# A change to a kernel

A Trainium2 kernel in raw Bass. Each change is traced through the code before it is run; then its result is given, and at the end why.

## The inputs

The reference program's inputs, by name, type and shape:

~~~text
x: float32 [10000, 768]
src: int32 [12500]
dst: int32 [12500]
L0_gnn_norm_g: float32 [768]
L0_gnn_norm_b: float32 [768]
L0_gnn_W1: float32 [768, 768]
L0_gnn_a_src1: float32 [4, 192]
L0_gnn_a_dst1: float32 [4, 192]
L0_gnn_b1: float32 [768]
L0_gnn_W2: float32 [768, 192]
L0_gnn_a_src2: float32 [2, 96]
L0_gnn_a_dst2: float32 [2, 96]
L0_gnn_b2: float32 [192]
L0_gnn_Wu: float32 [960, 768]
L0_gnn_bu: float32 [768]
L1_gnn_W_fc: float32 [64, 64]
L1_gnn_attn_l: float32 [12, 64]
L1_gnn_attn_r: float32 [12, 64]
L1_gnn_W_res: float32 [64, 64]
L2_gnn_W: float32 [768, 768]
L2_gnn_b: float32 [768]
L3_gnn_W1: float32 [768, 768]
L3_gnn_b1: float32 [768]
L3_gnn_W2: float32 [768, 768]
L3_gnn_b2: float32 [768]
~~~

## The kernel

This version passes the check below. Parts that the changes do not touch are left out, as marked.

~~~python
import concourse.bass as bass
from concourse import mybir
from concourse.alu_op_type import AluOpType as ALU
from contextlib import ExitStack
F32 = mybir.dt.float32
F32R = mybir.dt.float32r
BF16 = mybir.dt.bfloat16
I32 = mybir.dt.int32
ACT = mybir.ActivationFunctionType
AX = mybir.AxisListType
P = 128
N = 10000
E = 12500
D = 768
NT = (N + P - 1) // P
LAST_ROWS = N - (NT - 1) * P
GROUP = 4
NC = -(-E // (P * GROUP)) * GROUP
# ... lines 19 to 21 left out
EP, EC = 125, 100
FAR = 20000
# ... lines 24 to 26 left out
KC = D // P
HALF = D // 2
H_MAX = 12
AGG_W = D + H_MAX
# ... lines 31 to 33 left out
SC = SG * GROUP
# ... lines 35 to 43 stand in the diff
    def __init__(self, sem, per):
        self.sem, self.per = sem, per
# ... lines 46 to 49 left out
    def link(self, eng, ins):
        self.n += 1
        ins.then_inc(self.sem, 1)
        eng.wait_ge(self.sem, self.base + self.n)
# ... lines 54 to 59 left out
    def sem(name):
        held.append(nc.alloc_semaphore(prefix + name))
        return held[-1]
# ... lines 63 to 96 left out
def build(nc, a, out):
    dram = lambda name, shape, dt=F32: nc.dram_tensor(name, shape, dt, kind="Internal").ap()
    packed = dram("packed", ((NC + 2) * P, 2))
    agg = dram("agg", (N, AGG_W))
    h1 = dram("h1", (N, C1))
    sc1 = dram("sc1", (N, 10))
    h2 = dram("h2", (N, HX))
    out2 = dram("out2", (N, 192))
    u = dram("u", (N, CU))
# ... lines 106 to 111 stand in the diff
        def sb(name, shape, dt=F32):
            return ctx.enter_context(nc.sbuf_tensor(name, shape, dt))
        g = {
# ... lines 115 to 122 left out
            "one_i": sb("one_i", [P, NT], I32), "sq": sb("sq", [P, NT]),
# ... lines 124 to 126 left out
            "cont_f": sb("cont_f", [NC, P]), "cont_b": sb("cont_b", [NC, P]),
# ... lines 128 to 134 stand in the diff
            g["rows_x"] = mid_sb("rows_x", [P, SC, D + 25])
# ... lines 136 to 151 left out
    def to(self, t):
        while self.t < t:
            self.step(self.t)
            self.t += 1
def rest_groups(eng, g, body):
    total = eng.value_load(g["total_i"][0:1, 0:1], min_val=0, max_val=E)
    with eng.If(total > SG * GROUP * P):
        with eng.Fori(0, (NG - SG) // 2) as k:
# ... lines 160 to 166 stand in the diff
        def overlay(name, *makers):
# ... lines 168 to 174 left out
        sem = semaphores(nc, ctx, "fr_")
# ... lines 176 to 183 left out
        scrap = sb("scrap", [P, 1])
        const = sb("const", [P, C1])
# ... lines 186 to 190 left out
        (w1_hi, w1_lo), (ring, kept_rows, stage) = overlay(
            "a",
            lambda s: (s("w1_hi", [P, KC, C1], F32R), s("w1_lo", [P, KC, C1], F32R)),
            lambda s: (lambda r: (r[:, 0:GROUP * 2 * C1].rearrange("p (c k f) -> p c k f", c=GROUP, k=2),
                                  r[:, 0:SC * 2 * HX].rearrange("p (c k f) -> p c k f", c=SC, k=2),
                                  s("stage", [P, GROUP, 2, HX])))(s("rows", [P, SC * 2 * HX])))
# ... lines 197 to 203 stand in the diff
            return s("w1t", [96, 8, D]), s("w2x", [96, 8, HB]), s("att2", [96, 2, 192]), early
# ... lines 205 to 217 left out
        def late_tiles(s):
            return {n: s(n, shape, dt) for n, shape, dt in (
# ... lines 220 to 244 stand in the diff
        pa = ctx.enter_context(nc.psum_tensor("fr_pa", [P, 512], F32))
        pb = ctx.enter_context(nc.psum_tensor("fr_pb", [P, 512], F32))
        HALF1 = C1 // 2
# ... lines 248 to 250 left out
        built, turned, hi_done, split_done = sem("built"), sem("turned"), sem("hi_done"), sem("split_done")
# ... lines 252 to 259 stand in the diff
                                                                  sem("wu_rounded"), sem("wu_ready"))
        up_made, up_const = sem("up_made"), sem("up_const")
        edges_in, consts, pads, padded, counted, offset, ranks = (sem("edges_in"), sem("consts"), sem("pads"), sem("padded"),
                                                                  sem("counted"), sem("offset"), sem("ranks"))
        packs, slots, hots, hist, deg_done, deg_root, node_done, sc_stored = (
            sem("packs"), sem("slots"), sem("hots"), sem("hist"), sem("deg_done"), sem("deg_root"), sem("node_done"), sem("sc_stored"))
# ... lines 266 to 268 left out
        counted2, offset2, ranked2, turned2, ranks2, slots2, packs2 = (sem("counted2"), sem("offset2"), sem("ranked2"), sem("turned2"),
# ... lines 270 to 276 stand in the diff
                self.scored, self.up, self.edges, self.edges_up = sem(tag + "scored"), sem(tag + "up"), sem(tag + "edges"), sem(tag + "edges_up")
# ... lines 278 to 292 left out
        @block.sync
# ... lines 294 to 311 stand in the diff
                    sp.wait_ge(built if t - UNROLL < NT else turned, t - UNROLL + 1)
                sp.dma_start(ins[0:n, slot, :], tile_rows(a["x"], tile_of(t))).then_inc(loaded[slot], 16)
            def store(t):
                slot, n = t % UNROLL, rows_of(tile_of(t))
                if t < NT:
                    sp.wait_ge(out_ready, 2 * t + 2)
                    sp.dma_start(tile_rows(h1, t), outs[0:n, slot, :]).then_inc(stored[slot], 16)
# ... lines 319 to 363 left out
            sp.wait_ge(packs, 16 * EC)
            sp.dma_start(pt["sd_r"][:, :, :], packed[P:P + NC * P, :].rearrange("(c j) w -> c j w", j=P)).then_inc(reloaded, 16)
            sp.dma_start(pt["prv"][:, :], packed.rearrange("(c j) w -> c j w", j=P)[0:NC, P - 1, 1:2],
                         allow_slow_non_contiguous=True).then_inc(reloaded, 16)
            sp.dma_start(pt["nxt"][:, :], packed.rearrange("(c j) w -> c j w", j=P)[2:NC + 2, 0, 1:2],
                         allow_slow_non_contiguous=True).then_inc(reloaded, 16)
# ... lines 370 to 375 stand in the diff
            sp.dma_start(pt["nxt"][:, :], packed2.rearrange("(c j) w -> c j w", j=P)[2:NC + 2, 0, 1:2],
# ... lines 377 to 383 left out
        def _(pool):
# ... lines 385 to 401 left out
                                    fill=1.0, base=-(P - 1), pattern=[[0, 1]], channel_multiplier=1).then_inc(consts, 1)
# ... lines 403 to 408 stand in the diff
            pool.wait_ge(padded, 16)
            pool.wait_ge(ranks, 1)
            bound = pool.to_reg((NC + 2) * P - 1)
            def place(first, turn):
                if first:
                    pool.wait_ge(packs, turn * (16 * GROUP))
                nc.gpsimd.tensor_copy(pt["ix4"][:, :], pt["rank_i"][:, bass.ds(turn * GROUP, GROUP)]).then_inc(slots, 1)
# ... lines 416 to 418 left out
                for j in range(GROUP):
                    nc.gpsimd.indirect_dma_start(packed, bass.IndirectOffsetOnAxis(ap=pt["ix4"][:, j:j + 1], axis=0),
                                                 pt["rec4"][:, j, :], None, bounds_check=bound,
                                                 oob_is_err=False).then_inc(packs, 16)
            place(False, 0)
            with pool.Fori(1, EC // GROUP) as i:
# ... lines 425 to 443 stand in the diff
                nc.gpsimd.indirect_dma_start(dest, None, table, bass.IndirectOffsetOnAxis(ap=index, axis=0),
                                             bounds_check=N - 1, oob_is_err=False).then_inc(done, inc)
# ... lines 446 to 481 left out
            def put(l, c, table, wide):
                pool.wait_ge(l.kept, c + 1)
                nc.gpsimd.indirect_dma_start(table, bass.IndirectOffsetOnAxis(ap=g["put_i"][:, c:c + 1], axis=0),
                                             gt["sums"][:, c % GROUP, 0:wide], None,
                                             bounds_check=N - 1, oob_is_err=False).then_inc(l.put[c % GROUP], 16)
            def sum_rest(l, table, rows, into, wide):
                def body(r):
# ... lines 489 to 494 left out
                    for j in range(GROUP):
                        pool.wait_ge(l.r_kept, r * GROUP + (j + 1))
                        take_wait(nc, g, gt["scr"][:, 3 + j:4 + j])
                        nc.gpsimd.indirect_dma_start(into, bass.IndirectOffsetOnAxis(ap=gt["ixr"][:, 2, j:j + 1], axis=0),
                                                     gt["sums"][:, j, 0:wide], None,
                                                     bounds_check=N - 1, oob_is_err=False).then_inc(l.r_put, 16)
# ... lines 501 to 529 left out
        def _(dve):
            v, n = nc.vector, [0]
            def link(made):
                n[0] += 1
                made.then_inc(dve_self, 1)
                dve.wait_ge(dve_self, n[0])
# ... lines 536 to 538 left out
            link(v.tensor_copy(pt["rec"][:, :, 0], pt["s_i"][:, :]))
            link(v.tensor_copy(pt["rec"][:, :, 1], pt["d_i"][:, :]))
            link(v.tensor_tensor(pt["diff"][:, :], pt["rec"][:, :, 0], pt["rec"][:, :, 1], ALU.not_equal))
            link(v.tensor_tensor(pt["same"][:, :], pt["rec"][:, :, 0], pt["rec"][:, :, 1], ALU.is_equal))
            v.tensor_tensor_scan(pt["rank"][:, :], pt["diff"][:, :], pt["zero"][:, :], 0.0, ALU.add, ALU.add).then_inc(counted, 1)
            link(v.tensor_scalar(pt["hi_i"][:, :], pt["d_i"][:, :], 7, None, ALU.arith_shift_right))
            link(v.tensor_scalar(pt["lo_i"][:, :], pt["d_i"][:, :], P - 1, None, ALU.bitwise_and))
            link(v.tensor_copy(pt["hi_f"][:, :], pt["hi_i"][:, :]))
            link(v.tensor_copy(pt["lo_f"][:, :], pt["lo_i"][:, :]))
            dve.wait_ge(offset, 1)
            link(v.tensor_scalar(pt["rank"][:, :], pt["rank"][:, :], pb[0:EP, 0:1], float(P - 1 - FAR), ALU.add, ALU.add))
            link(v.tensor_tensor(pt["rank"][:, :], pt["rank"][:, :], pt["diff"][:, :], ALU.mult))
# ... lines 551 to 584 stand in the diff
                if t >= 2:
# ... lines 586 to 612 left out
            def step(t):
# ... lines 614 to 618 left out
                if t < T:
# ... lines 620 to 641 stand in the diff
            dve.wait_ge(hist, EC // HC)
            v.tensor_scalar(pt["deg"][:, :], pa[:, 0:NT], 1.0, None, ALU.add).then_inc(deg_done, 1)
            link(v.tensor_copy(g["own"][:, :], pa[:, NT:2 * NT]))
            link(v.tensor_scalar(g["own1"][:, :], g["own"][:, :], 1.0, None, ALU.add))
            link(v.tensor_scalar(g["has_own"][:, :], g["own"][:, :], 1.0, None, ALU.min))
            link(v.tensor_tensor(g["has_in"][:, :], pt["deg"][:, :], g["own1"][:, :], ALU.subtract))
            link(v.tensor_scalar(g["has_in"][:, :], g["has_in"][:, :], 1.0, None, ALU.min))
# ... lines 649 to 665 stand in the diff
            link(v.tensor_copy(sc_o[:, :, 8], g["own"][:, :]))
# ... lines 667 to 675 left out
            link(v.tensor_copy(pt["dst_c"][:, :], pb[:, 128:128 + NC]))
# ... lines 677 to 715 left out
            link(v.tensor_scalar(pt["tmp_c"][:, :], pt["dst_c"][:, :], -float(FAR), None, ALU.add))
            link(v.tensor_tensor(pt["tmp_c"][:, :], pt["tmp_c"][:, :], g["last_c"][:, :], ALU.mult))
            link(v.tensor_scalar(pt["tmp_c"][:, :], pt["tmp_c"][:, :], float(FAR), None, ALU.add))
            v.tensor_copy(g["put_i"][:, :], pt["tmp_c"][:, :]).then_inc(lists_done, 1)
# ... lines 720 to 729 left out
            link(v.tensor_tensor_scan(pt["rank2"][:, :], multi[:, :], pt["c2f"][:, :], 0.0, ALU.add, ALU.add))
            v.tensor_copy(pt["tot2"][:, :], pt["rank2"][:, P - 1:P]).then_inc(counted2, 1)
            link(v.tensor_copy(pt["rec2"][:, :, 0], g["src_i"][:, 0:NC]))
            link(v.tensor_copy(pt["rec2"][:, :, 1], pt["dst_c"][:, :]))
            bg.to(AT_R2 + 1)
            dve.wait_ge(offset2, 1)
            link(v.tensor_scalar(pt["rank2"][:, :], pt["rank2"][:, :], pb[0:NC, 0:1], float(P - 1 - FAR), ALU.add, ALU.add))
            link(v.tensor_tensor(pt["rank2"][:, :], pt["rank2"][:, :], multi[:, :], ALU.mult))
            link(v.tensor_copy(g["total2_i"][:, :], pb[:, 1:2]))
# ... lines 739 to 744 stand in the diff
            vb = pt["vb"]
            for r in range(3):
                bg.to(AT_V + 2 * r + 1)
                dve.wait_ge(v_made, r + 1)
                v.tensor_copy(vb[:, :, :].rearrange("p k c -> p (k c)")[:, 512 * r:512 * r + 512], pa[:, :]).then_inc(v_read, 1)
# ... lines 750 to 754 left out
                link(v.tensor_tensor(wu[:, s, s * P:(s + 1) * P], wu[:, s, s * P:(s + 1) * P], g["ident"][:, :], ALU.add))
# ... lines 756 to 770 left out
            for s in range(KC):
                bg.to(AT_LO + s + 1)
                dve.wait_ge(wu_rounded, s + 1)
                v.tensor_tensor(wu_lo[:, s, :], wu[:, s, :], wu_hi[:, s, :].bitcast(F32), ALU.subtract).then_inc(wu_ready, 1)
# ... lines 775 to 777 left out
            v.memset(scrap[:, :], 0.0).then_inc(up_made, 1)
            bg.to(AT_L2)
            dve.wait_ge(reloaded2, 48)
# ... lines 781 to 786 stand in the diff
            link(v.tensor_copy(pt["s2b"][:, 0:P - 1], pt["s2f"][:, 1:P]))
            link(v.tensor_tensor(pt["c2f"][:, :], dst, pt["prv"][:, :].to_broadcast([NC, P]), ALU.is_equal))
# ... lines 789 to 803 left out
            link(v.tensor_tensor(pt["tmp_c"][:, :], pt["tmp_c"][:, :], pb[:, 400:400 + NC], ALU.mult))
            link(v.tensor_scalar(pt["tmp_c"][:, :], pt["tmp_c"][:, :], float(FAR), None, ALU.add))
# ... lines 806 to 947 left out
# ... lines 948 to 966 stand in the diff
                nc.scalar.activation(root[:, s2, :], mv[:, s2, 1:2], ACT.Sqrt, bias=g["eps"][:, 0:1]).then_inc(rooted, 1)
            def normalise(t):
# ... lines 969 to 971 left out
                if t >= 2:
                    act.wait_ge(turned, t - 1)
# ... lines 974 to 980 left out
            def copy_out(t):
# ... lines 982 to 984 left out
                nc.scalar.activation(outs[:, slot, :].rearrange("p (a f) -> p a f", a=2), prods[t % 2][:, :, 0:HALF1],
                                     ACT.Copy).then_inc(prod_read, 1)
            def step(t):
# ... lines 988 to 991 left out
# ... lines 992 to 997 stand in the diff
            nc.scalar.activation(g["sq"][:, :], pt["deg"][:, :], ACT.Sqrt).then_inc(deg_root, 1)
            for s in range(KC):
                bg.to(AT_LO + s)
                act.wait_ge(wu_made, 1)
                nc.scalar.activation(wu_hi[:, s, :], pt["wu"][:, s, :], ACT.Copy).then_inc(wu_rounded, 1)
# ... lines 1003 to 1033 left out
        def _(pe):
            ident = g["ident"]
            pe.wait_ge(consts, 10)
            pe.wait_ge(counted, 1)
# ... lines 1038 to 1055 stand in the diff
                    for q in (2 * h, 2 * h + 1):
# ... lines 1057 to 1076 stand in the diff
                else:
# ... lines 1078 to 1100 left out
            def step(t):
                if t < T:
                    turn_over(t)
# ... lines 1104 to 1115 stand in the diff
            bg.to(AT_LISTS)
            pe.wait_ge(reloaded, 48)
            nc.tensor.transpose(pb[:, 0:NC], pt["sd_r"][:, :, 0], idn)
            nc.tensor.transpose(pb[:, 128:128 + NC], pt["sd_r"][:, :, 1], idn).then_inc(lists_up, 1)
# ... lines 1120 to 1125 left out
            nc.tensor.transpose(pb[:, 400:400 + NC], pt["is_last"][:, :], idn).then_inc(rows_up, 1)
# ... lines 1127 to 1129 left out
            nc.tensor.matmul(pb[0:NC, 0:1], pt["before"][0:NC, 0:NC], pt["tot2"][:, :], start=True, stop=True)
# ... lines 1131 to 1136 stand in the diff
                bg.to(AT_V + 2 * r)
# ... lines 1138 to 1151 left out
                made.then_inc(up_const, 1)
            bg.to(AT_L2)
            pe.wait_ge(up_made, 2)
# ... lines 1155 to 1160 stand in the diff
            nc.tensor.transpose(pb[:, 300:300 + NC], pt["end_r"][:, :], idn)
            nc.tensor.transpose(pb[:, 400:400 + NC], pt["is_last"][:, :], idn).then_inc(rows_up2, 1)
# ... lines 1163 to 1224 left out
def update_pass(nc, g, u, out2, x1, sc3):
    with ExitStack() as ctx:
        def sb(name, shape, dt=F32):
            return ctx.enter_context(nc.sbuf_tensor("up_" + name, shape, dt))
        sem = semaphores(nc, ctx, "up_")
# ... lines 1230 to 1233 left out
        part, scrap = sb("part", [P, 2, 24]), sb("scrap", [P, 1])
        stats, mv = sb("stats", [P, 2, 2, 6]), sb("mv", [P, 2, 2])
        root, rstd, shift = sb("root", [P, 2, 1]), sb("rstd", [P, 2, 1]), sb("shift", [P, 2, 1])
        turned_ps = ctx.enter_context(nc.psum_tensor("up_turned_ps", [P, 2, 512], F32))
        prods = [ctx.enter_context(nc.psum_tensor(f"up_prod{i}", [P, 2, 512], F32)) for i in range(2)]
# ... lines 1239 to 1242 left out
        padded, turned, copied, multiplied, prod_read = sem("padded"), sem("turned"), sem("copied"), sem("multiplied"), sem("prod_read")
# ... lines 1244 to 1350 left out
                    made = nc.tensor.transpose(turned_ps[:, slot % 2, k * P:(k + 1) * P], o2[:, slot, k * P:(k + 1) * P], g["ident"][:, :])
# ... lines 1352 to 1369 left out
def third_layer(nc, g, x1, sc3, agg):
# ... lines 1371 to 1373 left out
    with ExitStack() as ctx:
        def sb(name, shape, dt=F32):
            return ctx.enter_context(nc.sbuf_tensor("l1_" + name, shape, dt))
        sem = semaphores(nc, ctx, "l1_")
# ... lines 1378 to 1389 left out
        scrap = sb("scrap", [P, 1 + GROUP])
# ... lines 1391 to 1394 left out
        pa = ctx.enter_context(nc.psum_tensor("l1_pa", [P, 512], F32))
        pb = ctx.enter_context(nc.psum_tensor("l1_pb", [P, 512], F32))
# ... lines 1397 to 1421 left out
        ident = g["ident"]
# ... lines 1423 to 1466 left out
                nc.gpsimd.tensor_copy(ix[:, 2, :], g["put_i"][:, bass.ds(r * GROUP + SC, GROUP)]).then_inc(r_copied, 1)
# ... lines 1468 to 1480 left out
            def link(made):
                n[0] += 1
                made.then_inc(dve_self, 1)
                dve.wait_ge(dve_self, n[0])
# ... lines 1485 to 1757 left out
def multi_sum(nc, g, tag, table, weights, bias):
    with ExitStack() as ctx:
        def sb(name, shape, dt=F32):
            return ctx.enter_context(nc.sbuf_tensor(f"{tag}s_{name}", shape, dt))
        sem = semaphores(nc, ctx, f"{tag}s_")
        rows = sb("rows", [P, S2, D])
        scrap = sb("scrap", [P, 3])
# ... lines 1765 to 1767 left out
        w_st = sb("w_st", [P, KC, D])
# ... lines 1769 to 1879 left out
def heads_pass(nc, g, a, x1, agg, x2):
    H, F = 12, D
    with ExitStack() as ctx:
        def sb(name, shape, dt=F32):
            return ctx.enter_context(nc.sbuf_tensor("hds_" + name, shape, dt))
        sem = semaphores(nc, ctx, "hds_")
# ... lines 1886 to 1890 left out
        w_st = sb("w_st", [P, 2, P])
        stats, mv = sb("stats", [P, 2, 2, 6]), sb("mv", [P, 2, 2])
        root, rstd, shift = sb("root", [P, 2, 1]), sb("rstd", [P, 2, 1]), sb("shift", [P, 2, 1])
        scrap, scrap_p = sb("scrap", [P, 1]), sb("scrap_p", [P, 1])
        turned_ps = ctx.enter_context(nc.psum_tensor("hds_turned_ps", [P, 2 * KC, P], F32))
        prods = [ctx.enter_context(nc.psum_tensor(f"hds_prod{i}", [P, 2, 512], F32)) for i in range(2)]
# ... lines 1897 to 1901 left out
        turned, hi_done, multiplied, prod_read = sem("turned"), sem("hi_done"), sem("multiplied"), sem("prod_read")
# ... lines 1903 to 1957 left out
                v.scalar_tensor_tensor(own_w[:, slot % 2, :], more[:, slot, F:F + H], g["has_in"][:, bass.ds(t, 1)],
                                       g["has_own"][:, bass.ds(t, 1)].to_broadcast([P, H]), ALU.mult, ALU.add).then_inc(owned, 1)
# ... lines 1960 to 1962 left out
                v.scalar_tensor_tensor(x[:, s2, :], more[:, slot, 0:F], g["has_in"][:, bass.ds(t, 1)], x[:, s2, :],
                                       ALU.mult, ALU.add).then_inc(built, 1)
# ... lines 1965 to 2043 left out
                    nc.tensor.transpose(turned_ps[:, KC + s, :], row[:, slot, s * P:(s + 1) * P], g["ident"][:, :])
                pe.wait_ge(built, t + 1)
                for s in range(KC):
                    made = nc.tensor.transpose(turned_ps[:, s, :], x[:, slot % 2, s * P:(s + 1) * P], g["ident"][:, :])
# ... lines 2048 to 2065 left out
def conv_pass(nc, g, tag, table, out, res=None, last=False):
    with ExitStack() as ctx:
        def sb(name, shape, dt=F32):
            return ctx.enter_context(nc.sbuf_tensor(f"{tag}_{name}", shape, dt))
        sem = semaphores(nc, ctx, f"{tag}_")
# ... lines 2071 to 2080 left out
        scrap, scrap_p = sb("scrap", [P, 1]), sb("scrap_p", [P, 1])
        stats, mv = sb("stats", [P, 2, 2, 6]), sb("mv", [P, 2, 2])
        root, rstd, shift = sb("root", [P, 2, 1]), sb("rstd", [P, 2, 1]), sb("shift", [P, 2, 1])
        w_hi, w_lo, const = g["w_hi"], g["w_lo"], g["w_const"]
        turned_ps = ctx.enter_context(nc.psum_tensor(f"{tag}_turned_ps", [P, 8, P], F32))
        prods = [ctx.enter_context(nc.psum_tensor(f"{tag}_prod{i}", [P, 2, 512], F32)) for i in range(2)]
# ... lines 2087 to 2090 left out
        turned, hi_done, split_done = sem("turned"), sem("hi_done"), sem("split_done")
# ... lines 2092 to 2113 left out
                nc.gpsimd.tensor_copy(ix[:, slot:slot + 1], g["one_i"][:, bass.ds(t, 1)]).then_inc(indexed, 1)
# ... lines 2115 to 2126 left out
                v.scalar_tensor_tensor(x[:, s2, :], more[:, slot, :], g["has_in"][:, bass.ds(t, 1)], x[:, s2, :],
                                       ALU.mult, ALU.add).then_inc(built, 1)
# ... lines 2129 to 2233 left out
                    made = nc.tensor.transpose(turned_ps[:, s, :], x[:, slot % 2, s * P:(s + 1) * P], g["ident"][:, :])
# ... lines 2235 to 2269 left out
~~~

## The check

Each version is built for the chip and then run in the instruction-level simulator with its race detector on. The run must end, and the outputs must be finite and agree with the reference within bounds. A version can fail by a data race, a semaphore race, a deadlock, NaN or inf, wrong values, a read of memory that it has not written, or a refusal by the build. The simulator fills memory that was never written with NaN and refuses most reads of bytes that still belong to an earlier tile.

## Change 1, to the kernel above

~~~diff
--- before.py
+++ after.py
@@ -35,9 +35,9 @@
 HB, HX, HC = 198, 196, 10
 C1 = 4 * HB
 CU = D + 24
-AT_HIST, AT_NODE, AT_RELOAD, AT_LISTS = 4, 15, 26, 30
+AT_HIST, AT_NODE, AT_RELOAD, AT_LISTS = 4, 25, 29, 31
 AT_V, AT_LO, AT_OWN = 38, 60, 71
-AT_R2, AT_L2 = 35, 68
+AT_R2, AT_L2 = 36, 68
 AT_A, AT_B = 98, 138
 assert EP * EC == E and NT % UNROLL == 3
 class Count:
@@ -106,6 +106,7 @@
     x1 = dram("x1", (N, D + 25))
     sc3 = dram("sc3", (N, 25))
     packed2 = dram("packed2", ((NC + 2) * P, 2))
+    sources = dram("sources", (NT * P, 1))
     x2 = dram("x2", (2 * N, D))
     x3 = dram("x3", (2 * N, D))
     with ExitStack() as ctx:
@@ -128,7 +129,7 @@
             "row_f": sb("row_f", [H_MAX, NC]), "row_b": sb("row_b", [H_MAX, NC]),
             "w_up": sb("w_up", [P, 2, CU]), "v_sum": sb("v_sum", [P, 24]),
         }
-        first_layers(nc, g, a, packed, packed2, agg, h1, sc1, h2, out2, u, x2, x3)
+        first_layers(nc, g, a, packed, packed2, sources, agg, h1, sc1, h2, out2, u, x2, x3)
         with ExitStack() as mid:
             def mid_sb(name, shape, dt=F32):
                 return mid.enter_context(nc.sbuf_tensor(name, shape, dt))
@@ -160,7 +161,7 @@
             for j in (0, 1):
                 with eng.If(total > k * (2 * GROUP * P) + (SG + j) * GROUP * P):
                     body(k * 2 + j)
-def first_layers(nc, g, a, packed, packed2, agg, h1, sc1, h2, out2, u, x2, x3):
+def first_layers(nc, g, a, packed, packed2, sources, agg, h1, sc1, h2, out2, u, x2, x3):
     with ExitStack() as ctx:
         def sb(name, shape, dt=F32):
             return ctx.enter_context(nc.sbuf_tensor("fr_" + name, shape, dt))
@@ -197,7 +198,7 @@
         (w1, w_st), hots_, (wu_hi, wu_lo) = overlay(
             "b",
             lambda s: (s("w1", [P, KC, D]), s("w_st", [P, KC, C1])),
-            lambda s: {"lo_hot": s("lo_hot", [EP, 2, HC * P], BF16), "hi_hot": s("hi_hot", [EP, 2, HC * 4 * NT], BF16)},
+            lambda s: {"lo_hot": s("lo_hot", [EP, 2, HC * P], BF16), "hi_hot": s("hi_hot", [EP, 2, HC * 2 * NT], BF16)},
             lambda s: (s("wu_hi", [P, KC, CU], F32R), s("wu_lo", [P, KC, CU], F32R)))
         def setup_tiles(s):
             early = {n: s(n, [EP, EC], dt) for n, dt in (("s_i", I32), ("d_i", I32), ("hi_i", I32), ("lo_i", I32), ("zero", F32))}
@@ -220,25 +221,25 @@
                 ("wu", [P, KC, CU], F32), ("vb", [P, 2, D], F32), ("vx", [P, D], F32),
                 ("is_last", [NC, P], F32), ("end_r", [NC, P], F32), ("val", [NC, P], F32),
                 ("s2f", [NC, P], F32), ("s2b", [NC, P], F32), ("c2f", [NC, P], F32), ("c2b", [NC, P], F32), ("tot2", [NC, 1], F32),
-                ("rank2", [NC, P], F32), ("rec2", [P, NC, 2], F32), ("rank2_i", [P, NC], I32), ("ix2", [P, GROUP], I32),
+                ("rank2", [NC, P], F32), ("rec2", [P, NC, 2], F32), ("rank2_i", [P, NC], I32), ("ix2", [P, 2, GROUP], I32),
+                ("from_r", [P, NC], F32), ("fr2", [P, GROUP], F32),
                 ("rc2", [P, GROUP, 2], F32))}
         def prep_tiles(s):
             return {n: s(n, shape, dt) for n, shape, dt in (
-                ("hi_f", [EP, EC], F32), ("lo_f", [EP, EC], F32), ("src_hi", [EP, EC], F32), ("src_lo", [EP, EC], F32),
-                ("rec", [EP, EC, 2], F32),
+                ("hi_f", [EP, EC], F32), ("lo_f", [EP, EC], F32), ("rec", [EP, EC, 2], F32),
                 ("diff", [EP, EC], F32), ("same", [EP, EC], F32), ("rank", [EP, EC], F32),
                 ("rank_i", [EP, EC], I32), ("ix4", [EP, GROUP], I32), ("rec4", [EP, GROUP, 2], F32),
                 ("pad", [P, (NC + 2) * 2], F32),
                 ("dst_c", [P, NC], F32), ("sd_r", [NC, P, 2], F32), ("prv", [NC, 1], F32), ("nxt", [NC, 1], F32),
                 ("carry_r", [NC, 1], F32),
-                ("tmp_c", [P, NC], F32), ("deg", [P, NT], F32), ("node", [P, NT], F32), ("node_f", [P, NT], F32), ("one_f", [P, NT], F32), ("tmp_n", [P, NT], F32),
+                ("tmp_c", [P, NC], F32), ("deg", [P, NT], F32), ("node", [P, NT], F32), ("node_f", [P, NT], F32), ("one_r", [NT, P], F32),
                 ("all_f", [NC, 1], F32), ("all_b", [NC, 1], F32),
                 ("before", [P, P], F32), ("scr_p", [P, 8], F32))}
         (w1t, w2x, att2, early), pt, gt = overlay("c", setup_tiles, late_tiles, graph_tiles)
         pt.update(prep_tiles(sb))
         pt.update(early)
         pt.update(hots_)
-        b_col, g_col, b1_col = sb("b_col", [P, KC]), sb("g_col", [P, KC]), sb("b1_col", [96, 8])
+        b_col, g_col, b1_col, c_col = sb("b_col", [P, KC]), sb("g_col", [P, KC]), sb("b1_col", [96, 8]), sb("c_col", [96, 8])
         b2_col, w_fc, att_t = sb("b2_col", [P, 2]), sb("w_fc", [64, 64]), sb("att_t", [64, 2, 12])
         turned_ps = ctx.enter_context(nc.psum_tensor("fr_turned_ps", [P, 8, P], F32))
         prods = [ctx.enter_context(nc.psum_tensor(f"fr_prod{i}", [P, 2, 512], F32)) for i in range(2)]
@@ -252,8 +253,9 @@
         multiplied, prod_read, out_ready = sem("multiplied"), sem("prod_read"), sem("out_ready")
         spread, rooted, shifted = sem("spread"), sem("rooted"), sem("shifted")
         dve_self = sem("dve_self")
-        w1_in, w2_in, small_in, wu_in = sem("w1_in"), sem("w2_in"), sem("small_in"), sem("wu_in")
-        w1_turned, w1t_act, w1t_dve = sem("w1_turned"), sem("w1t_act"), sem("w1t_dve")
+        w1_in, w2_in, small_in, wu_in = [sem(f"w1_in{s}") for s in range(KC)], sem("w2_in"), sem("small_in"), sem("wu_in")
+        att1_in = sem("att1_in")
+        w1_turned, w1t_act, bias_ps, bias_read = sem("w1_turned"), sem("w1t_act"), sem("bias_ps"), sem("bias_read")
         w2_made, folded, st_act, st_dve = sem("w2_made"), sem("folded"), sem("st_act"), sem("st_dve")
         const_ps, const_read, w1_rounded, w1_ready = sem("const_ps"), sem("const_read"), sem("w1_rounded"), sem("w1_ready")
         up_zero, v_made, v_read, wu_made, wu_rounded, wu_ready = (sem("up_zero"), sem("v_made"), sem("v_read"), sem("wu_made"),
@@ -270,7 +272,7 @@
                                                                        sem("ranks2"), sem("slots2"), sem("packs2"))
         padded2, packs2_r, reloaded2, rows_done2, rows_up2, lists_up2 = (sem("padded2"), sem("packs2_r"), sem("reloaded2"),
                                                                          sem("rows_done2"), sem("rows_up2"), sem("lists_up2"))
-        placed2 = sem("placed2")
+        placed2, padded3, named, named_in, named_up = sem("placed2"), sem("padded3"), sem("named"), sem("named_in"), sem("named_up")
         class Layer:
             def __init__(self, tag):
                 self.zeroed, self.scores_in, self.fetched = sem(tag + "zeroed"), sem(tag + "scores_in"), sem(tag + "fetched")
@@ -294,18 +296,9 @@
         def _(sp):
             sp.dma_start(pt["s_i"][:, :], a["src"].rearrange("(p c) -> p c", p=EP)).then_inc(edges_in, 16)
             sp.dma_start(pt["d_i"][:, :], a["dst"].rearrange("(p c) -> p c", p=EP)).then_inc(edges_in, 16)
-            sp.dma_start(w1[:, :, :], a["L0_gnn_W1"].rearrange("(s p) c -> p s c", p=P)).then_inc(w1_in, 16)
             sp.dma_start(w2x[:, :, 0:192], a["L0_gnn_W2"].rearrange("(q p) c -> p q c", p=96)).then_inc(w2_in, 16)
-            sp.dma_start(att2[:, 0, :], a["L0_gnn_a_src2"].rearrange("h c -> (h c)").partition_broadcast(96)).then_inc(w2_in, 16)
-            sp.dma_start(att2[:, 1, :], a["L0_gnn_a_dst2"].rearrange("h c -> (h c)").partition_broadcast(96)).then_inc(w2_in, 16)
-            with nc.allow_non_contiguous_dma(reason="small transposed loads"):
-                for k, name in enumerate(("L0_gnn_a_src1", "L0_gnn_a_dst1")):
-                    for q in range(8):
-                        sp.dma_start(w2x[:, q, 196 + k:197 + k], a[name][q // 2, 96 * (q % 2):96 * (q % 2) + 96].rearrange("(p o) -> p o", o=1)
-                                     ).then_inc(w2_in, 16)
-                sp.dma_start(b_col[:, :], a["L0_gnn_norm_b"].rearrange("(s p) -> p s", p=P)).then_inc(small_in, 16)
-                sp.dma_start(g_col[:, :], a["L0_gnn_norm_g"].rearrange("(s p) -> p s", p=P)).then_inc(small_in, 16)
-                sp.dma_start(b1_col[:, :], a["L0_gnn_b1"].rearrange("(q p) -> p q", p=96)).then_inc(small_in, 16)
+            for s in range(KC):
+                sp.dma_start(w1[:, s, :], a["L0_gnn_W1"][s * P:(s + 1) * P, :]).then_inc(w1_in[s], 16)
             def load(t):
                 slot, n = t % UNROLL, rows_of(tile_of(t))
                 if t >= UNROLL:
@@ -370,6 +363,8 @@
             bg.to(AT_L2 - 3)
             sp.wait_ge(packs2, 16 * SC)
             sp.wait_ge(placed2, 1)
+            sp.wait_ge(named, 16 * SC)
+            sp.dma_start(pt["one_r"][:, :], sources.rearrange("(t p) w -> t (p w)", p=P)).then_inc(named_in, 16)
             sp.dma_start(pt["sd_r"][:, :, :], packed2[P:P + NC * P, :].rearrange("(c j) w -> c j w", j=P)).then_inc(reloaded2, 16)
             sp.dma_start(pt["prv"][:, :], packed2.rearrange("(c j) w -> c j w", j=P)[0:NC, P - 1, 1:2],
                          allow_slow_non_contiguous=True).then_inc(reloaded2, 16)
@@ -403,6 +398,7 @@
             pool.wait_ge(pads, 1)
             pool.dma_start(packed.rearrange("(p c) w -> p (c w)", p=P), pt["pad"][:, :]).then_inc(padded, 16)
             pool.dma_start(packed2.rearrange("(p c) w -> p (c w)", p=P), pt["pad"][:, :]).then_inc(padded2, 16)
+            pool.dma_start(sources.rearrange("(p c) w -> p (c w)", p=P), pt["pad"][:, 0:NT]).then_inc(padded3, 16)
             nc.gpsimd.memset(zrow[:, :], 0.0).then_inc(up_zero, 1)
             nc.gpsimd.memset(g["w_up"][:, :, :], 0.0).then_inc(up_zero, 1)
             nc.gpsimd.memset(b2_col[:, :], 0.0).then_inc(up_zero, 1)
@@ -425,19 +421,26 @@
                 place(True, i)
             pool.wait_ge(padded2, 16)
             pool.wait_ge(ranks2, 1)
+            pool.wait_ge(padded3, 16)
             for c in range(SC):
-                pool.wait_ge(turned, AT_R2 + 4 + c // 2)
+                pool.wait_ge(turned, AT_R2 + 4 + c)
+                nc.gpsimd.indirect_dma_start(sources, bass.IndirectOffsetOnAxis(ap=g["put_i"][:, c:c + 1], axis=0),
+                                             pt["from_r"][:, c:c + 1], None, bounds_check=N - 1, oob_is_err=False).then_inc(named, 16)
                 nc.gpsimd.indirect_dma_start(packed2, bass.IndirectOffsetOnAxis(ap=pt["rank2_i"][:, c:c + 1], axis=0),
                                              pt["rec2"][:, c, :], None, bounds_check=bound, oob_is_err=False).then_inc(packs2, 16)
             def place_rest(r):
-                nc.gpsimd.tensor_copy(pt["ix2"][:, :], pt["rank2_i"][:, bass.ds(r * GROUP + SC, GROUP)]).then_inc(slots2, 1)
+                nc.gpsimd.tensor_copy(pt["ix2"][:, 0, :], pt["rank2_i"][:, bass.ds(r * GROUP + SC, GROUP)]).then_inc(slots2, 1)
+                nc.gpsimd.tensor_copy(pt["ix2"][:, 1, :], g["put_i"][:, bass.ds(r * GROUP + SC, GROUP)]).then_inc(slots2, 1)
+                nc.gpsimd.tensor_copy(pt["fr2"][:, :], pt["from_r"][:, bass.ds(r * GROUP + SC, GROUP)]).then_inc(slots2, 1)
                 nc.gpsimd.tensor_copy(pt["rc2"][:, :, :], pt["rec2"][:, bass.ds(r * GROUP + SC, GROUP), :]).then_inc(slots2, 1)
-                pool.wait_ge(slots2, r * 2 + 2)
+                pool.wait_ge(slots2, r * 4 + 4)
                 take_wait(nc, g, pt["scr_p"][:, 3:4])
                 for j in range(GROUP):
-                    nc.gpsimd.indirect_dma_start(packed2, bass.IndirectOffsetOnAxis(ap=pt["ix2"][:, j:j + 1], axis=0),
+                    nc.gpsimd.indirect_dma_start(packed2, bass.IndirectOffsetOnAxis(ap=pt["ix2"][:, 0, j:j + 1], axis=0),
                                                  pt["rc2"][:, j, :], None, bounds_check=bound, oob_is_err=False).then_inc(packs2_r, 16)
-                pool.wait_ge(packs2_r, r * (16 * GROUP) + 16 * GROUP)
+                    nc.gpsimd.indirect_dma_start(sources, bass.IndirectOffsetOnAxis(ap=pt["ix2"][:, 1, j:j + 1], axis=0),
+                                                 pt["fr2"][:, j:j + 1], None, bounds_check=N - 1, oob_is_err=False).then_inc(packs2_r, 16)
+                pool.wait_ge(packs2_r, r * (32 * GROUP) + 32 * GROUP)
             rest_groups(pool, g, place_rest)
             nc.gpsimd.memset(pt["scr_p"][:, 4:5], 0.0).then_inc(placed2, 1)
             def rows_from(table, dest, index, done, inc=16):
@@ -551,34 +554,32 @@
             link(v.tensor_scalar(pt["rank"][:, :], pt["rank"][:, :], float(FAR), None, ALU.add))
             v.tensor_copy(pt["rank_i"][:, :], pt["rank"][:, :]).then_inc(ranks, 1)
             link(v.tensor_copy(g["total_i"][:, :], pb[:, 1:2]))
-            dve.wait_ge(w2_in, 16 * 19)
+            dve.wait_ge(w2_in, 16 * 3)
             scratch = outs[0:96, :, :].rearrange("p a f -> p (a f)")[:, 0:8 * 192].rearrange("p (q c) -> p q c", q=8)
             for k in range(2):
                 link(v.tensor_tensor(scratch, w2x[:, :, 0:192], att2[:, k:k + 1, :].to_broadcast([96, 8, 192]), ALU.mult))
                 for h in range(2):
                     link(v.tensor_reduce(w2x[:, :, 192 + 2 * k + h], scratch[:, :, h * 96:(h + 1) * 96], AX.X, ALU.add))
             v.memset(scrap[:, :], 0.0).then_inc(w2_made, 1)
-            link(v.tensor_scalar(pt["hi_i"][:, :], pt["s_i"][:, :], 7, None, ALU.arith_shift_right))
-            link(v.tensor_scalar(pt["lo_i"][:, :], pt["s_i"][:, :], P - 1, None, ALU.bitwise_and))
-            link(v.tensor_copy(pt["src_hi"][:, :], pt["hi_i"][:, :]))
-            link(v.tensor_copy(pt["src_lo"][:, :], pt["lo_i"][:, :]))
-            link(v.tensor_tensor(pt["src_hi"][:, :], pt["src_hi"][:, :], pt["diff"][:, :], ALU.mult))
-            link(v.tensor_tensor(pt["src_lo"][:, :], pt["src_lo"][:, :], pt["diff"][:, :], ALU.mult))
-            flat = [turned_ps[:, :, :].rearrange("p s c -> p (s c)"), prods[0][:, :, :].rearrange("p a f -> p (a f)")]
-            for q in range(1, 8, 2):
-                dve.wait_ge(w1_turned, q + 1)
-                v.tensor_copy(w1t[:, q, :], flat[1][0:96, 0:D]).then_inc(w1t_dve, 1)
-            for s in range(1, KC, 2):
-                dve.wait_ge(folded, s + 1)
-                v.tensor_copy(w_st[:, s, :].rearrange("p (a f) -> p a f", a=2), prods[s % 2][:, :, 0:HALF1]).then_inc(st_dve, 1)
-            dve.wait_ge(const_ps, 1)
-            link(v.tensor_copy(const[:, :].rearrange("p (a f) -> p a f", a=2), prods[0][:, :, 0:HALF1]))
-            v.memset(scrap[:, :], 0.0).then_inc(const_read, 1)
-            dve.wait_ge(small_in, 48)
-            for s in range(KC):
+            def fold_low(s):
                 dve.wait_ge(w1_rounded, s + 1)
                 v.scalar_tensor_tensor(w1_lo[:, s, :], w_st[:, s, :], g_col[:, s:s + 1], w1_hi[:, s, :].bitcast(F32),
                                        ALU.mult, ALU.subtract).then_inc(w1_ready, 1)
+            def fold_all():
+                dve.wait_ge(bias_ps, 1)
+                link(v.tensor_copy(c_col[:, :], pa[0:96, 400:408]))
+                v.memset(scrap[:, :], 0.0).then_inc(bias_read, 1)
+                dve.wait_ge(small_in, 48)
+                for s in range(1, KC, 2):
+                    dve.wait_ge(folded, s + 1)
+                    v.tensor_copy(w_st[:, s, :].rearrange("p (a f) -> p a f", a=2), prods[s % 2][:, :, 0:HALF1]).then_inc(st_dve, 1)
+                    fold_low(s - 1)
+                    fold_low(s)
+            def fold_const():
+                dve.wait_ge(const_ps, 1)
+                link(v.tensor_copy(const[:, 0:HALF1], pa[:, 0:HALF1]))
+                link(v.tensor_copy(const[:, HALF1:C1], pb[:, 0:HALF1]))
+                v.memset(scrap[:, :], 0.0).then_inc(const_read, 1)
             def stat(t):
                 s2, slot = t % 2, t % UNROLL
                 dve.wait_ge(loaded[slot], 16 * (t // UNROLL + 1))
@@ -620,22 +621,23 @@
                     low(t)
             stat(0)
             shift_of(0)
+            fold_all()
             bg = Steps(step)
+            bg.to(1)
+            fold_const()
             iota_p = g["iota"][0:EP, :].unsqueeze(1).to_broadcast([EP, HC, P])
             iota_t = g["iota"][0:EP, 0:NT].unsqueeze(1).to_broadcast([EP, HC, NT])
             for i in range(EC // HC):
-                bg.to(AT_HIST + i)
+                bg.to(AT_HIST + 2 * i)
                 if i >= 2:
                     dve.wait_ge(hist, i - 1)
                 cols = slice(i * HC, (i + 1) * HC)
                 lo3 = pt["lo_hot"][:, i % 2, :].rearrange("p (c j) -> p c j", c=HC)
-                hi4 = pt["hi_hot"][:, i % 2, :].rearrange("p (c k t) -> p c k t", c=HC, k=4)
+                hi4 = pt["hi_hot"][:, i % 2, :].rearrange("p (c k t) -> p c k t", c=HC, k=2)
                 v.tensor_tensor(lo3, pt["lo_f"][:, cols].unsqueeze(2).to_broadcast([EP, HC, P]), iota_p, ALU.is_equal).then_inc(hots, 1)
-                link(v.tensor_tensor(hi4[:, :, 0, :], pt["hi_f"][:, cols].unsqueeze(2).to_broadcast([EP, HC, NT]), iota_t, ALU.is_equal))
-                v.tensor_tensor(hi4[:, :, 2, :], hi4[:, :, 0, :], pt["src_hi"][:, cols].unsqueeze(2).to_broadcast([EP, HC, NT]),
-                                ALU.mult).then_inc(hots, 1)
-                v.tensor_tensor(hi4[:, :, 3, :], hi4[:, :, 0, :], pt["src_lo"][:, cols].unsqueeze(2).to_broadcast([EP, HC, NT]),
-                                ALU.mult).then_inc(hots, 1)
+                v.tensor_tensor(hi4[:, :, 0, :], pt["hi_f"][:, cols].unsqueeze(2).to_broadcast([EP, HC, NT]), iota_t, ALU.is_equal).then_inc(hots, 1)
+                bg.to(AT_HIST + 2 * i + 1)
+                dve.wait_ge(hots, 3 * i + 2)
                 v.tensor_tensor(hi4[:, :, 1, :], hi4[:, :, 0, :], pt["same"][:, cols].unsqueeze(2).to_broadcast([EP, HC, NT]),
                                 ALU.mult).then_inc(hots, 1)
             bg.to(AT_NODE)
@@ -649,17 +651,6 @@
             link(v.tensor_scalar(pt["node_f"][:, :], g["has_in"][:, :], -float(FAR), float(FAR), ALU.mult, ALU.add))
             link(v.tensor_tensor(pt["node_f"][:, :], pt["node_f"][:, :], pt["node"][:, :], ALU.add))
             link(v.tensor_copy(g["in_i"][:, :], pt["node_f"][:, :]))
-            link(v.tensor_tensor(pt["tmp_n"][:, :], pt["deg"][:, :], g["own1"][:, :], ALU.subtract))
-            link(v.tensor_scalar(pt["tmp_n"][:, :], pt["tmp_n"][:, :], 1.0, None, ALU.is_equal))
-            link(v.scalar_tensor_tensor(pt["one_f"][:, :], pa[:, 2 * NT:3 * NT], float(P), pt["node"][:, :], ALU.mult, ALU.subtract))
-            link(v.tensor_tensor(pt["one_f"][:, :], pa[:, 3 * NT:4 * NT], pt["one_f"][:, :], ALU.add))
-            link(v.tensor_scalar(pt["one_f"][:, :], pt["one_f"][:, :], -float(N), None, ALU.add))
-            link(v.tensor_tensor(pt["one_f"][:, :], pt["one_f"][:, :], pt["tmp_n"][:, :], ALU.mult))
-            link(v.tensor_tensor(pt["one_f"][:, :], pt["one_f"][:, :], pt["node"][:, :], ALU.add))
-            link(v.tensor_scalar(pt["one_f"][:, :], pt["one_f"][:, :], float(N - FAR), None, ALU.add))
-            link(v.tensor_tensor(pt["one_f"][:, :], pt["one_f"][:, :], g["has_in"][:, :], ALU.mult))
-            link(v.tensor_scalar(pt["one_f"][:, :], pt["one_f"][:, :], float(FAR), None, ALU.add))
-            link(v.tensor_copy(g["one_i"][:, :], pt["one_f"][:, :]))
             bg.to(AT_NODE + 1)
             dve.wait_ge(deg_root, 1)
             link(v.reciprocal(g["dinv"][:, :], g["sq"][:, :]))
@@ -739,6 +730,10 @@
             v.tensor_scalar(pt["rank2"][:, :], pt["rank2"][:, :], float(FAR), None, ALU.add).then_inc(ranked2, 1)
             bg.to(AT_R2 + 2)
             dve.wait_ge(turned2, 1)
+            link(v.tensor_scalar(pt["from_r"][:, :], pt["dst_c"][:, :], float(N), None, ALU.add))
+            link(v.tensor_tensor(pt["from_r"][:, :], pt["from_r"][:, :], pt["rec2"][:, :, 0], ALU.subtract))
+            link(v.tensor_tensor(pt["from_r"][:, :], pt["from_r"][:, :], pb[:, 256:256 + NC], ALU.mult))
+            link(v.tensor_tensor(pt["from_r"][:, :], pt["from_r"][:, :], pt["rec2"][:, :, 0], ALU.add))
             v.tensor_copy(pt["rank2_i"][:, :], pb[:, 128:128 + NC]).then_inc(ranks2, 1)
             dve.wait_ge(ranks2, 1)
             dve.wait_ge(wu_in, 16 * 9)
@@ -781,6 +776,8 @@
             dve.wait_ge(lists_up2, 1)
             link(v.tensor_copy(g["src2_i"][:, :], pb[:, 0:NC]))
             link(v.tensor_scalar(pt["tmp_c"][:, :], pb[:, 128:128 + NC], float(N - FAR), None, ALU.add))
+            dve.wait_ge(named_up, 1)
+            link(v.tensor_copy(g["one_i"][:, :], pb[:, 256:256 + NT]))
             link(v.memset(pt["s2f"][:, :], 0.0))
             link(v.tensor_tensor(pt["s2f"][:, 1:P], sd_r[:, 1:P, 1], sd_r[:, 0:P - 1, 1], ALU.is_equal))
             link(v.memset(pt["s2b"][:, :], 0.0))
@@ -948,19 +945,33 @@
             bg.to(T + 4)
         @block.scalar
         def _(act):
-            flat = turned_ps[:, :, :].rearrange("p s c -> p (s c)")
-            for q in range(0, 8, 2):
-                act.wait_ge(w1_turned, q + 1)
-                nc.scalar.activation(w1t[:, q, :], flat[0:96, 0:D], ACT.Copy).then_inc(w1t_act, 1)
-            for s in range(0, KC, 2):
-                act.wait_ge(folded, s + 1)
-                nc.scalar.activation(w_st[:, s, :].rearrange("p (a f) -> p a f", a=2), prods[s % 2][:, :, 0:HALF1],
-                                     ACT.Copy).then_inc(st_act, 1)
-            act.wait_ge(small_in, 48)
-            act.wait_ge(st_act, KC // 2)
-            act.wait_ge(st_dve, KC // 2)
+            act.dma_start(att2[:, 0, :], a["L0_gnn_a_src2"].rearrange("h c -> (h c)").partition_broadcast(96)).then_inc(w2_in, 16)
+            act.dma_start(att2[:, 1, :], a["L0_gnn_a_dst2"].rearrange("h c -> (h c)").partition_broadcast(96)).then_inc(w2_in, 16)
+            with nc.allow_non_contiguous_dma(reason="small transposed loads"):
+                act.dma_start(b_col[:, :], a["L0_gnn_norm_b"].rearrange("(s p) -> p s", p=P)).then_inc(small_in, 16)
+                act.dma_start(g_col[:, :], a["L0_gnn_norm_g"].rearrange("(s p) -> p s", p=P)).then_inc(small_in, 16)
+                act.dma_start(b1_col[:, :], a["L0_gnn_b1"].rearrange("(q p) -> p q", p=96)).then_inc(small_in, 16)
+                for k, name in enumerate(("L0_gnn_a_src1", "L0_gnn_a_dst1")):
+                    for q in range(8):
+                        act.dma_start(w2x[:, q, 196 + k:197 + k], a[name][q // 2, 96 * (q % 2):96 * (q % 2) + 96].rearrange("(p o) -> p o", o=1)
+                                      ).then_inc(att1_in, 16)
             for s in range(KC):
+                act.wait_ge(w1_turned, s + 1)
+                nc.scalar.activation(w1t[:, :, s * P:(s + 1) * P], (turned_ps[:, :, :], prods[0][:, :, :].rearrange("p a (b c) -> p (a b) c", b=4))[s % 2][0:96],
+                                     ACT.Copy).then_inc(w1t_act, 1)
+            def fold_high(s):
+                act.wait_ge(st_dve if s % 2 else st_act, s // 2 + 1)
                 nc.scalar.activation(w1_hi[:, s, :], w_st[:, s, :], ACT.Copy, scale=g_col[:, s:s + 1]).then_inc(w1_rounded, 1)
+            def fold_all():
+                act.wait_ge(small_in, 48)
+                for s in range(0, KC, 2):
+                    act.wait_ge(folded, s + 1)
+                    nc.scalar.activation(w_st[:, s, :].rearrange("p (a f) -> p a f", a=2), prods[s % 2][:, :, 0:HALF1],
+                                         ACT.Copy).then_inc(st_act, 1)
+                    if s:
+                        fold_high(s - 1)
+                    fold_high(s)
+                fold_high(KC - 1)
             def root_of(t):
                 s2 = t % 2
                 act.wait_ge(spread, t + 1)
@@ -992,6 +1003,7 @@
                 if NT <= t - 2 < T:
                     copy_out(t - 2)
             normalise(0)
+            fold_all()
             bg = Steps(step)
             bg.to(AT_NODE + 1)
             act.wait_ge(deg_done, 1)
@@ -1038,18 +1050,24 @@
             last_rank = pt["rank"][:, EC - 1:EC]
             nc.tensor.matmul(pb[0:EP, 0:1], pt["before"][0:EP, 0:EP], last_rank, start=True, stop=True)
             nc.tensor.matmul(pb[:, 1:2], g["ones"][0:EP, :], last_rank, start=True, stop=True).then_inc(offset, 1)
-            flat = [turned_ps[:, :, :].rearrange("p s c -> p (s c)"), prods[0][:, :, :].rearrange("p a f -> p (a f)")]
-            pe.wait_ge(w1_in, 16)
+            for s in range(KC):
+                pe.wait_ge(w1_in[s], 16)
+                if s >= 2:
+                    pe.wait_ge(w1t_act, s - 1)
+                flat = (turned_ps[:, :, :], prods[0][:, :, :].rearrange("p a (b c) -> p (a b) c", b=4))[s % 2]
+                for q in range(8):
+                    made = nc.tensor.transpose(flat[0:96, q, :], w1[:, s, 96 * q:96 * q + 96], ident[:, :])
+                made.then_inc(w1_turned, 1)
+            pe.wait_ge(small_in, 48)
             for q in range(8):
-                if q >= 2:
-                    pe.wait_ge((w1t_act, w1t_dve)[q % 2], q // 2)
                 for s in range(KC):
-                    made = nc.tensor.transpose(flat[q % 2][0:96, s * P:(s + 1) * P], w1[:, s, 96 * q:96 * q + 96], ident[:, :])
-                made.then_inc(w1_turned, 1)
+                    made = nc.tensor.matmul(pa[0:96, 400 + q:401 + q], w1[:, s, 96 * q:96 * q + 96], b_col[:, s:s + 1],
+                                            start=(s == 0), stop=(s == KC - 1), skip_group_check=True)
+            made.then_inc(bias_ps, 1)
             pe.wait_ge(w2_made, 1)
-            pe.wait_ge(w1t_act, 4)
-            pe.wait_ge(w1t_dve, 4)
-            for s in range(KC):
+            pe.wait_ge(att1_in, 16 * 16)
+            pe.wait_ge(w1t_act, KC)
+            def fold(s):
                 if s >= 2:
                     pe.wait_ge((st_act, st_dve)[s % 2], s // 2)
                 for h in range(4):
@@ -1057,20 +1075,18 @@
                         made = nc.tensor.matmul(prods[s % 2][:, h // 2, HB * (h % 2):HB * (h % 2) + HB], w1t[:, q, s * P:(s + 1) * P],
                                                 w2x[:, q, :], start=(q == 2 * h), stop=(q == 2 * h + 1))
                 made.then_inc(folded, 1)
-            pe.wait_ge(st_act, KC // 2)
-            pe.wait_ge(st_dve, KC // 2)
-            pe.wait_ge(small_in, 48)
-            for half in range(2):
-                for s in range(KC):
-                    made = nc.tensor.matmul(prods[0][:, half, 0:HALF1], b_col[:, s:s + 1].to_broadcast([P, P]),
-                                            w_st[:, s, half * HALF1:(half + 1) * HALF1], start=(s == 0),
-                                            stop=(s == KC - 1 and half == 1), skip_group_check=True)
-                if half == 0:
-                    for q in range(8):
-                        made = nc.tensor.matmul(prods[0][:, 0, 0:HX], b1_col[:, q:q + 1].to_broadcast([96, P]), w2x[:, q, 0:HX],
-                                                start=False, stop=(q == 7), skip_group_check=True)
-            made.then_inc(const_ps, 1)
-            pe.wait_ge(const_read, 1)
+            def fold_const():
+                pe.wait_ge(bias_read, 1)
+                pe.wait_ge(ranks, 1)
+                for h in range(4):
+                    for q in (2 * h, 2 * h + 1):
+                        made = nc.tensor.matmul((pa, pb)[h // 2][:, HB * (h % 2):HB * (h % 2) + HB], c_col[:, q:q + 1].to_broadcast([96, P]),
+                                                w2x[:, q, :], start=(q == 2 * h), stop=(q == 2 * h + 1 and h > 0), skip_group_check=True)
+                    if h == 0:
+                        for q in range(8):
+                            made = nc.tensor.matmul(pa[:, 0:HX], b1_col[:, q:q + 1].to_broadcast([96, P]), w2x[:, q, 0:HX],
+                                                    start=False, stop=(q == 7), skip_group_check=True)
+                made.then_inc(const_ps, 1)
             def turn_over(t):
                 if t < NT:
                     pe.wait_ge(built, t + 1)
@@ -1104,12 +1120,18 @@
                 if 0 <= t - 1 < T:
                     multiply(t - 1)
             bg = Steps(step)
+            for s in range(KC):
+                fold(s)
+            pe.wait_ge(st_act, KC // 2)
+            pe.wait_ge(st_dve, KC // 2)
+            bg.to(1)
+            fold_const()
             for i in range(EC // HC):
-                bg.to(AT_HIST + i + 1)
-                pe.wait_ge(hots, 4 * (i + 1))
+                bg.to(AT_HIST + 2 * i + 2)
+                pe.wait_ge(hots, 3 * (i + 1))
                 for c in range(HC):
-                    made = nc.tensor.matmul(pa[:, 0:4 * NT], pt["lo_hot"][:, i % 2, c * P:(c + 1) * P],
-                                            pt["hi_hot"][:, i % 2, c * 4 * NT:(c + 1) * 4 * NT],
+                    made = nc.tensor.matmul(pa[:, 0:2 * NT], pt["lo_hot"][:, i % 2, c * P:(c + 1) * P],
+                                            pt["hi_hot"][:, i % 2, c * 2 * NT:(c + 1) * 2 * NT],
                                             start=(i == 0 and c == 0), stop=(i == EC // HC - 1 and c == HC - 1), skip_group_check=True)
                 made.then_inc(hist, 1)
             idn = ident[0:NC, 0:NC]
@@ -1131,6 +1153,7 @@
             nc.tensor.matmul(pb[:, 1:2], g["ones"][0:NC, :], pt["tot2"][:, :], start=True, stop=True).then_inc(offset2, 1)
             bg.to(AT_R2 + 2)
             pe.wait_ge(ranked2, 1)
+            nc.tensor.transpose(pb[:, 256:256 + NC], pt["s2f"][:, :], idn)
             nc.tensor.transpose(pb[:, 128:128 + NC], pt["rank2"][:, :], idn).then_inc(turned2, 1)
             pe.wait_ge(wu_in, 16 * 9)
             for r in range(3):
@@ -1155,6 +1178,8 @@
             pe.wait_ge(reloaded2, 48)
             nc.tensor.transpose(pb[:, 0:NC], pt["sd_r"][:, :, 0], idn)
             nc.tensor.transpose(pb[:, 128:128 + NC], pt["sd_r"][:, :, 1], idn).then_inc(lists_up2, 1)
+            pe.wait_ge(named_in, 16)
+            nc.tensor.transpose(pb[:, 256:256 + NT], pt["one_r"][:, :], ident[0:NT, 0:NT]).then_inc(named_up, 1)
             bg.to(AT_L2 + 2)
             pe.wait_ge(rows_done2, 1)
             nc.tensor.matmul(pb[:, 200:200 + NC], pt["carry_r"][:, :].to_broadcast([NC, P]), idn, start=True, stop=True)
~~~

### Trace

1. Hunks in order.
- Step constants: AT_NODE 25, AT_RELOAD 29, AT_LISTS 31, AT_R2 36.
- New DRAM `sources` [10112, 1] (NT = 79).
- `hi_hot` shrinks to 2·NT columns; `ix2` becomes [P,2,GROUP]; new `from_r`, `fr2`, `one_r`, `c_col`.
- Semaphores: `w1_in[s]`, `att1_in`, `bias_ps`, `bias_read`, `padded3`, `named`, `named_in`, `named_up`.
- Sync: `w1` loaded per s; small loads leave; reload of `one_r`.
- Pool: pads `sources`, scatters `from_r` by `put_i`; new counts on `slots2`, `packs2_r`.
- Vector: `fold_all`, `fold_const` (reads `pa`, `pb`), histogram split over two steps, `from_r`, `one_i` from `pb[:, 256:335]`.
- Scalar: issues small loads, copies `w1t` per s, `fold_all`.
- PE: transposes per s, bias matmuls into `pa[0:96, 400:408]`, `fold_const` into `pa`/`pb`, 2·NT histogram, two new transposes into `pb`.

2. DMA counts. `w2_in` gets `w2x[:, :, 0:192]` and two `att2` loads: 48, matching `16 * 3`. `att1_in` gets 16 loads: 256, matching `16 * 16`. `small_in` gets three: 48. Each `w1_in[s]` has one DMA. Every wait is the full total.

3. `w1t` transposes. s=0 writes `turned_ps`, s=1 `prods[0]` viewed as [P, 8, 128]; each output is 128 fp32 inside one bank. s=2 waits `w1t_act` ≥ 1 (copy of s=0), s=3 ≥ 2, s=5 ≥ 4. `fold(0)` rewrites `prods[0]` behind `pe.wait_ge(w1t_act, KC)`. The buffers are ordered.

4. Bias groups. For each q the six matmuls run consecutively, `start=(s == 0)`; the next start clears bits only after the earlier column is finished, and the Trainium skill (PSUM — Partial Sum Buffer) states that such a clear leaves the data. `c_col` is copied after `bias_ps`; PE `fold_const` rewrites `pa` behind `pe.wait_ge(bias_read, 1)`.

5. Fold chain, tested for a cycle. Scalar: copy 0, high 0, copy 2, high 1 (`st_dve` ≥ 1), high 2, copy 4, high 3 (`st_dve` ≥ 2), high 4, high 5 (`st_dve` ≥ 3). `w1_rounded` rises in order 0..5. Vector: copy 1, low 0, low 1 (needs high 1, behind copy 2, needing `folded` ≥ 3; `fold(2)` needs only `st_act` ≥ 1). Copy 3 needs `fold(3)`, `st_dve` ≥ 1. Low 3 needs copy 4, `fold(4)`, `st_act` ≥ 2. Copy 5 needs `st_dve` ≥ 2. No cycle forms, and `normalise(0)` before it depends on `stat(0)`, which precedes the Vector `fold_all`.

6. PE `fold_const` groups. h=0 starts `pa[:, 0:198]`, the eight `b1_col` matmuls add to columns 0:196 before h=1 starts at 198; h=2, 3 fill `pb[:, 0:396]`. HALF1 = 396, so the Vector copies read written columns only.

7. `pb` before `fold_const`. Vector reads `pb[0:EP, 0:1]`, then increments `ranks`, then runs `link(v.tensor_copy(g["total_i"][:, :], pb[:, 1:2]))`, which `pe.wait_ge(ranks, 1)` does not cover. The link completes before the memset that increments `w2_made`, and PE passed `pe.wait_ge(w2_made, 1)` earlier, so the read is ordered ahead of the overwrite.

8. `pa` after `fold_const`. The removed block took `pe.wait_ge(const_read, 1)` with it. Is the histogram's first write `pa[:, 0:158]` still behind the Vector read of `pa[:, 0:HALF1]`? It waits `hots` ≥ 3. The third increment comes from Vector after `fold_const`, whose two copies are linked to completion. That orders it. The later `pb` transposes at AT_LISTS follow `hist`, so the same chain covers them. The Vector consumer of `const` lies in left-out lines.

9. `hots` and `hist`. Trip 0 raises `hots` to 1, 2, waits ≥ 2, then 3; trip 4: 13, 14, wait 14, 15; trip 9: wait 29, 30; PE waits 3, 15, 30. Slot reuse: trip i waits `hist` ≥ i−1, the group that read slot i%2. Cycle? Vector at step 4+2i needs group i−2, issued after PE step 2i+1; PE group i follows step 5+2i and needs `hots` given after Vector step 4+2i. Last group follows PE step 23, Vector waits `hist` ≥ 10 after step 24. The margins hold for dependences of one or two steps; the step bodies are partly left out.

10. The `s2f` transpose. `s2f` is [NC, P] fp32 in SBUF, output `pb[:, 256:356]`. Who writes it first? The printed memset of `s2f` comes at AT_L2, later. `multi` and `c2f` are read at the R2 stage; the lines defining `multi` (720 to 729) and any earlier `s2f` writes (677 to 715) are left out, so neither the write nor the identity of `multi` with `s2f` is decided here. All Vector work before `ranked2` is ordered ahead of the transpose by `pe.wait_ge(ranked2, 1)`, including the linked read of `pb[:, 1:2]`. `turned2` sits on the next transpose, and matmuls complete in program order (the Trainium skill, PSUM — Partial Sum Buffer).

11. `from_r` = src + m·(dst + N − src): the source where m = 0, dst + N where m = 1, as the removed arithmetic gave. Nodes without in-edges keep the `pad` value, whose fill is left out. The links finish before `ranks2`, which Pool waits on; `put_i` was written before linked Vector work that precedes `ranks2`.

12. `sources` in DRAM. The pad write is waited by `padded3` ≥ 16 before the scatters. `put_i` keeps only run ends below N. Sync waits `named` ≥ 16·SC, the total. The rest scatters: r=0 waits `slots2` ≥ 4 and `packs2_r` ≥ 128 (8 DMAs), r=1 ≥ 8 and 256; `placed2` follows them and Sync waits on it. The read into `one_r` is ordered after every writer.

13. Pool pacing. `turned` ≥ 40 + c; SG is left out. Sync stalls at step 65 for `named`. If SC reached NC = 100, Pool would need `turned` = 139 while loads stop near 65, a deadlock. The old pacing needed 39 + (SC−1)//2 under the same stall, and `rows_x` [P, SC, 793] fp32 at 3172 bytes per row bounds SC below 70. For SC up to about 24 the wait is 63 or less and is met; the value is not printed.

14. The new `one_r` transpose into `pb[:, 256:335]`. PE increments `lists_up2` on the transpose into `pb[:, 128:228]`, then waits only `named_in` and writes columns 256:335. Vector, released by `lists_up2`, reads `pb[:, 0:NC]` and `pb[:, 128:228]` meanwhile; its `named_up` wait comes after those reads. Nothing orders the PE write against them. The bytes are disjoint, but `pb` is [P, 512] fp32, one bank, all four quadrants. The Trainium skill (PSUM — Partial Sum Buffer) states that a PE write and a Vector read of one bank × quadrant collide even at disjoint columns. `named_in` is a separate DMA semaphore and delays PE only. This is a bank conflict that no line closes.

15. Afterwards, `one_i` is copied behind `named_up`, linked, before the work leading to `rows_done2`, which guards the write to `pb[:, 200:300]`.

16. Weighing. The unordered PE write in step 14 against the two Vector reads of the same bank stands in printed lines and holds on every schedule. The deadlock of step 13 and the `s2f` question of step 10 would come earlier but rest on unseen values. The forecast is a data race by PSUM bank conflict on `pb` at AT_L2.

Verdict before the run: it fails with a data race (chance of passing: 35 in 100).

### Result

The version failed with a data race.

~~~text
PsumBankConflict: PSUM bank conflict (core 0): DVE READ(fr_pb) and the earlier PE WRITE(fr_pb) both use PSUM bank 7, partitions 0-31, and nothing orders them: the earlier instruction is PE instruction #3124 and engine DVE is only synchronized with PE instructions through #3123.
Prior Instruction I-11067 :  PE Matmult wait:S[fr_named_in]>=16 out=[dt.float32@fr_pb_set+256:[[512, 128], [1, 79]]] in=[dt.float32@ident_set:[[128, 79], [1, 79]], dt.float32@fr_one_r_set:[[128, 79], [1, 128]]] start_tensor_calc=True stop_tensor_calc=True is_transpose=True tile_size=(128, 128) tile_position=(0, 0)  update:S[fr_named_up]++1
Current Instruction I-4643 : DVE TensorCopy wait:S[fr_lists_up2]>=1 out=[dt.int32@src2_i_set:[[100, 128], [1, 100]]] in=[dt.float32@fr_pb_set:[[512, 128], [1, 100]]]  update:S[fr_dve_self]++1
~~~

## Trying a fix

Step 14 found it: PE #3124 is the `one_r` transpose; `lists_up2` synchronizes DVE only through #3123, so the `src2_i` copy meets #3124 in bank 7. The repair must issue the `one_r` transpose before the one that increments `lists_up2`.

~~~diff
--- before.py
+++ after.py
@@ -1177,8 +1177,8 @@
             pe.wait_ge(up_made, 2)
             pe.wait_ge(reloaded2, 48)
+            pe.wait_ge(named_in, 16)
+            nc.tensor.transpose(pb[:, 256:256 + NT], pt["one_r"][:, :], ident[0:NT, 0:NT]).then_inc(named_up, 1)
             nc.tensor.transpose(pb[:, 0:NC], pt["sd_r"][:, :, 0], idn)
             nc.tensor.transpose(pb[:, 128:128 + NC], pt["sd_r"][:, :, 1], idn).then_inc(lists_up2, 1)
-            pe.wait_ge(named_in, 16)
-            nc.tensor.transpose(pb[:, 256:256 + NT], pt["one_r"][:, :], ident[0:NT, 0:NT]).then_inc(named_up, 1)
             bg.to(AT_L2 + 2)
             pe.wait_ge(rows_done2, 1)
~~~

All three transposes finish by `lists_up2`, so the Vector reads follow every PE write to the bank; `rows_done2` guards the next write. No count changes, and Sync issues the `named_in` load before the `reloaded2` loads, so the earlier wait closes no cycle. The remaining risks are wrong values, if `s2f` does not hold the `multi` flags or the pad value is unsuitable, and a later hidden race. A pass is more likely than not. Chance of passing: 77 in 100.

The patched version passed the check.

The pass confirms that the new order is accepted and deadlocks nowhere on the check's inputs; the patched version was not run on a chip. It cures the fault: `lists_up2` now covers all three transposes, so `dve.wait_ge(named_up, 1)` is left redundant. Given up is the chance to run the two `sd_r` transposes and the reads they release before `named_in` arrives. This order of the transposes is not the only possible repair, as the try's "must" suggests: moving `dve.wait_ge(named_up, 1)` above the copy into `src2_i` would also put both reads after the `one_r` transpose; that version was not run.

## Why change 1 failed

The deciding rule, from the PSUM page that step 14 cites, is that two engines must be ordered per bank and quadrant, not per address. Before the change, the transpose carrying `lists_up2` was PE's last printed write to `pb` before `pe.wait_ge(rows_done2, 1)`, which protected the reads. On a chip (not run), an overlap in time can give `PSUM_COLLISION`, status 1004, and wrong data in the reads, so wrong indices in `src2_i`.

The trace in hindsight. Step 14 decided it and holds.

Step 10 (first writer of `s2f`), step 13 (value of SG), step 8 (consumer of `const`), step 9 (step bodies), step 11 (fill of `pad`) and step 12 (`put_i`) rested on left-out lines. The patched version keeps what these steps examine, so in the simulator, on the check's inputs, the Pool pacing does not deadlock, `s2f` is written before its transpose, and the outputs agree with the reference. Step 14 also named the read of `pb[:, 128:228]`; the message reports the first read alone, and the patch orders both.

To carry over. When a PE write to a PSUM bank is added, check whether it comes after the increment that releases another engine's accesses to that bank in the same quadrants; if it does, something else must order the two. Disjoint columns and a separate semaphore waited on later do not order it against those accesses.
